# # Four-bank transpose rotation over the MLP's PSUM banks, the MLP layers moved to Gram batches 4 to 7, and a double-buffered `folded`

A Trainium2 kernel in raw Bass, reviewed for correctness before it was run.

## The reference

~~~python
import numpy as np
import jax
import jax.numpy as jnp
def _softmax(x, axis=-1):
    return jax.nn.softmax(x, axis=axis)
def _gelu(x):
    return jax.nn.gelu(x, approximate=True)
def _silu(x):
    return jax.nn.silu(x)
def _sigmoid(x):
    return jax.nn.sigmoid(x)
def _layernorm(x, axis=-1, eps=1e-05):
    m = jnp.mean(x, axis=axis, keepdims=True)
    v = jnp.var(x, axis=axis, keepdims=True)
    return (x - m) / jnp.sqrt(v + eps)
def _scatter_add(tgt, idx, src, axis=0):
    return tgt.at[idx].add(src)
def _segment_sum(src, seg, n):
    return jax.ops.segment_sum(src, seg, n)
kernel_name = 'mk_dlrm_tower_d1_rec_r8_b14fba'
def setup_inputs(seed: int=0):
    np.random.seed(seed)
    _w = jnp.asarray
    def _rec_inputs():
        import jax
        import jax.numpy as jnp
        _tk = jax.random.key(seed)
        dense_ctx = jax.random.normal(jax.random.fold_in(_tk, 190), (2048, 16), jnp.float32)
        ids = jnp.stack([jax.random.randint(jax.random.fold_in(_tk, 200 + f), (2048,), 0, v, jnp.int32) for f, v in enumerate([12500, 12500, 12500, 1250, 12500, 12500, 12500, 125000, 12500, 1250, 1000, 1000, 1250, 1000, 1250, 1250, 1250, 12500, 1000, 12500, 12500, 125000, 1000, 1250, 1000, 1250, 1000, 1000, 12500, 12500, 1000, 12500])], axis=1)
        tbl_0 = 0.05 * jax.random.normal(jax.random.fold_in(_tk, 500 + 0), (12500, 64), jnp.float32)
        tbl_1 = 0.05 * jax.random.normal(jax.random.fold_in(_tk, 500 + 1), (12500, 64), jnp.float32)
        tbl_2 = 0.05 * jax.random.normal(jax.random.fold_in(_tk, 500 + 2), (12500, 64), jnp.float32)
        tbl_3 = 0.05 * jax.random.normal(jax.random.fold_in(_tk, 500 + 3), (1250, 64), jnp.float32)
        tbl_4 = 0.05 * jax.random.normal(jax.random.fold_in(_tk, 500 + 4), (12500, 64), jnp.float32)
        tbl_5 = 0.05 * jax.random.normal(jax.random.fold_in(_tk, 500 + 5), (12500, 64), jnp.float32)
        tbl_6 = 0.05 * jax.random.normal(jax.random.fold_in(_tk, 500 + 6), (12500, 64), jnp.float32)
        tbl_7 = 0.05 * jax.random.normal(jax.random.fold_in(_tk, 500 + 7), (125000, 64), jnp.float32)
        tbl_8 = 0.05 * jax.random.normal(jax.random.fold_in(_tk, 500 + 8), (12500, 64), jnp.float32)
        tbl_9 = 0.05 * jax.random.normal(jax.random.fold_in(_tk, 500 + 9), (1250, 64), jnp.float32)
        tbl_10 = 0.05 * jax.random.normal(jax.random.fold_in(_tk, 500 + 10), (1000, 64), jnp.float32)
        tbl_11 = 0.05 * jax.random.normal(jax.random.fold_in(_tk, 500 + 11), (1000, 64), jnp.float32)
        tbl_12 = 0.05 * jax.random.normal(jax.random.fold_in(_tk, 500 + 12), (1250, 64), jnp.float32)
        tbl_13 = 0.05 * jax.random.normal(jax.random.fold_in(_tk, 500 + 13), (1000, 64), jnp.float32)
        tbl_14 = 0.05 * jax.random.normal(jax.random.fold_in(_tk, 500 + 14), (1250, 64), jnp.float32)
        tbl_15 = 0.05 * jax.random.normal(jax.random.fold_in(_tk, 500 + 15), (1250, 64), jnp.float32)
        tbl_16 = 0.05 * jax.random.normal(jax.random.fold_in(_tk, 500 + 16), (1250, 64), jnp.float32)
        tbl_17 = 0.05 * jax.random.normal(jax.random.fold_in(_tk, 500 + 17), (12500, 64), jnp.float32)
        tbl_18 = 0.05 * jax.random.normal(jax.random.fold_in(_tk, 500 + 18), (1000, 64), jnp.float32)
        tbl_19 = 0.05 * jax.random.normal(jax.random.fold_in(_tk, 500 + 19), (12500, 64), jnp.float32)
        tbl_20 = 0.05 * jax.random.normal(jax.random.fold_in(_tk, 500 + 20), (12500, 64), jnp.float32)
        tbl_21 = 0.05 * jax.random.normal(jax.random.fold_in(_tk, 500 + 21), (125000, 64), jnp.float32)
        tbl_22 = 0.05 * jax.random.normal(jax.random.fold_in(_tk, 500 + 22), (1000, 64), jnp.float32)
        tbl_23 = 0.05 * jax.random.normal(jax.random.fold_in(_tk, 500 + 23), (1250, 64), jnp.float32)
        tbl_24 = 0.05 * jax.random.normal(jax.random.fold_in(_tk, 500 + 24), (1000, 64), jnp.float32)
        tbl_25 = 0.05 * jax.random.normal(jax.random.fold_in(_tk, 500 + 25), (1250, 64), jnp.float32)
        tbl_26 = 0.05 * jax.random.normal(jax.random.fold_in(_tk, 500 + 26), (1000, 64), jnp.float32)
        tbl_27 = 0.05 * jax.random.normal(jax.random.fold_in(_tk, 500 + 27), (1000, 64), jnp.float32)
        tbl_28 = 0.05 * jax.random.normal(jax.random.fold_in(_tk, 500 + 28), (12500, 64), jnp.float32)
        tbl_29 = 0.05 * jax.random.normal(jax.random.fold_in(_tk, 500 + 29), (12500, 64), jnp.float32)
        tbl_30 = 0.05 * jax.random.normal(jax.random.fold_in(_tk, 500 + 30), (1000, 64), jnp.float32)
        tbl_31 = 0.05 * jax.random.normal(jax.random.fold_in(_tk, 500 + 31), (12500, 64), jnp.float32)
        _rk = jax.random.fold_in(_tk, 7)
        W_top1 = 0.0441942 * jax.random.normal(jax.random.fold_in(_tk, 801), (512, 512), jnp.float32)
        W_top2 = 0.0441942 * jax.random.normal(jax.random.fold_in(_tk, 802), (512, 256), jnp.float32)
        W_top3 = 0.0625 * jax.random.normal(jax.random.fold_in(_tk, 803), (256, 1), jnp.float32)
        b_top1 = jnp.zeros((512,), jnp.float32)
        b_top2 = jnp.zeros((256,), jnp.float32)
        return (dense_ctx, ids, tbl_0, tbl_1, tbl_2, tbl_3, tbl_4, tbl_5, tbl_6, tbl_7, tbl_8, tbl_9, tbl_10, tbl_11, tbl_12, tbl_13, tbl_14, tbl_15, tbl_16, tbl_17, tbl_18, tbl_19, tbl_20, tbl_21, tbl_22, tbl_23, tbl_24, tbl_25, tbl_26, tbl_27, tbl_28, tbl_29, tbl_30, tbl_31, W_top1, b_top1, W_top2, b_top2, W_top3)
    dense_ctx, ids, tbl_0, tbl_1, tbl_2, tbl_3, tbl_4, tbl_5, tbl_6, tbl_7, tbl_8, tbl_9, tbl_10, tbl_11, tbl_12, tbl_13, tbl_14, tbl_15, tbl_16, tbl_17, tbl_18, tbl_19, tbl_20, tbl_21, tbl_22, tbl_23, tbl_24, tbl_25, tbl_26, tbl_27, tbl_28, tbl_29, tbl_30, tbl_31, W_top1, b_top1, W_top2, b_top2, W_top3 = _rec_inputs()
    def _L0_rec_setup():
        import jax, jax.numpy as jnp
        import numpy as np
        NUM_FIELDS = 32
        key = jax.random.key(seed)
        x = jax.random.normal(key, (2048, NUM_FIELDS, 64), dtype=jnp.float32)
        return {'x': x}
    _L0_rec_all = _L0_rec_setup()
    _L0_rec_in = {k: v for k, v in _L0_rec_all.items() if k in ()}
    del _L0_rec_all
    return {'dense_ctx': dense_ctx, 'ids': ids, 'tbl_0': tbl_0, 'tbl_1': tbl_1, 'tbl_2': tbl_2, 'tbl_3': tbl_3, 'tbl_4': tbl_4, 'tbl_5': tbl_5, 'tbl_6': tbl_6, 'tbl_7': tbl_7, 'tbl_8': tbl_8, 'tbl_9': tbl_9, 'tbl_10': tbl_10, 'tbl_11': tbl_11, 'tbl_12': tbl_12, 'tbl_13': tbl_13, 'tbl_14': tbl_14, 'tbl_15': tbl_15, 'tbl_16': tbl_16, 'tbl_17': tbl_17, 'tbl_18': tbl_18, 'tbl_19': tbl_19, 'tbl_20': tbl_20, 'tbl_21': tbl_21, 'tbl_22': tbl_22, 'tbl_23': tbl_23, 'tbl_24': tbl_24, 'tbl_25': tbl_25, 'tbl_26': tbl_26, 'tbl_27': tbl_27, 'tbl_28': tbl_28, 'tbl_29': tbl_29, 'tbl_30': tbl_30, 'tbl_31': tbl_31, 'W_top1': W_top1, 'b_top1': b_top1, 'W_top2': W_top2, 'b_top2': b_top2, 'W_top3': W_top3}
def reference(dense_ctx, ids, tbl_0, tbl_1, tbl_2, tbl_3, tbl_4, tbl_5, tbl_6, tbl_7, tbl_8, tbl_9, tbl_10, tbl_11, tbl_12, tbl_13, tbl_14, tbl_15, tbl_16, tbl_17, tbl_18, tbl_19, tbl_20, tbl_21, tbl_22, tbl_23, tbl_24, tbl_25, tbl_26, tbl_27, tbl_28, tbl_29, tbl_30, tbl_31, W_top1, b_top1, W_top2, b_top2, W_top3):
    import jax
    import jax.numpy as jnp
    def _L0_rec_ref(x):
        import jax, jax.numpy as jnp
        import numpy as np
        NUM_FIELDS = 32
        n = x.shape[1]
        gram = jnp.einsum('bnd,bmd->bnm', x, x)
        rows, cols = jnp.triu_indices(n, k=1)
        inner_product = gram[:, rows, cols][..., None]
        return inner_product
    e = jnp.stack([tbl_0[ids[:, 0]], tbl_1[ids[:, 1]], tbl_2[ids[:, 2]], tbl_3[ids[:, 3]], tbl_4[ids[:, 4]], tbl_5[ids[:, 5]], tbl_6[ids[:, 6]], tbl_7[ids[:, 7]], tbl_8[ids[:, 8]], tbl_9[ids[:, 9]], tbl_10[ids[:, 10]], tbl_11[ids[:, 11]], tbl_12[ids[:, 12]], tbl_13[ids[:, 13]], tbl_14[ids[:, 14]], tbl_15[ids[:, 15]], tbl_16[ids[:, 16]], tbl_17[ids[:, 17]], tbl_18[ids[:, 18]], tbl_19[ids[:, 19]], tbl_20[ids[:, 20]], tbl_21[ids[:, 21]], tbl_22[ids[:, 22]], tbl_23[ids[:, 23]], tbl_24[ids[:, 24]], tbl_25[ids[:, 25]], tbl_26[ids[:, 26]], tbl_27[ids[:, 27]], tbl_28[ids[:, 28]], tbl_29[ids[:, 29]], tbl_30[ids[:, 30]], tbl_31[ids[:, 31]]], axis=1)
    z = _L0_rec_ref(e)
    z = z.reshape(z.shape[0], -1)
    h = jnp.concatenate([z, dense_ctx], axis=1)
    h = jnp.maximum(h @ W_top1 + b_top1, 0.0)
    h = jnp.maximum(h @ W_top2 + b_top2, 0.0)
    y = h @ W_top3
    return y
_drawn_inputs = setup_inputs
def setup_inputs(seed=0):
    import zlib
    import numpy as np
    out = dict(_drawn_inputs(seed))
    spreads = {'b_top1': (0.0, 0.1), 'b_top2': (0.0, 0.1)}
    factors = {}
    for name, (base, spread) in spreads.items():
        noise = np.random.default_rng([zlib.crc32(name.encode()), seed]).standard_normal(out[name].shape)
        drawn = base * np.exp(spread * noise) if base else spread * noise
        out[name] = jnp.asarray(drawn.astype(out[name].dtype))
    for name, factor in factors.items():
        out[name] = (out[name] * factor).astype(out[name].dtype)
    return out
~~~

## The kernel before

This version passed the check below.

~~~python
from contextlib import ExitStack
import numpy as np
import concourse.bass as bass
from concourse import mybir
BATCH, FIELDS, DIM, DENSE = 2048, 32, 64, 16
HIDDEN1, HIDDEN2 = 512, 256
P = 128
TILES = 2
SUPER = TILES * P
SUPERS = BATCH // SUPER
HALF = FIELDS // 2
QUAD = P // FIELDS
QUADS = SUPER // QUAD
BATCH_Q = 8
GRAM_BATCHES = QUADS // BATCH_Q
GROUP_F = 4
GROUPS = FIELDS // GROUP_F
CHUNKS = HALF // QUAD
OT1, OT2 = HIDDEN1 // P, HIDDEN2 // P
VOCAB = [12500, 12500, 12500, 1250, 12500, 12500, 12500, 125000, 12500, 1250, 1000, 1000, 1250, 1000, 1250, 1250,
         1250, 12500, 1000, 12500, 12500, 125000, 1000, 1250, 1000, 1250, 1000, 1000, 12500, 12500, 1000, 12500]
LOOKED_UP = sorted(range(FIELDS), key=lambda f: (VOCAB[f], f))[:12]
GATHERED = [f for f in range(FIELDS) if f not in LOOKED_UP]
SLOT_FIELD = LOOKED_UP + GATHERED
UNITS = len(LOOKED_UP)
LOOKED_GROUPS = UNITS // GROUP_F
TP = 125
SPAN = [VOCAB[f] // TP for f in LOOKED_UP]
SPAN_MAX = max(SPAN)
SPAN_AT = [sum(SPAN[:u]) for u in range(UNITS + 1)]
PARTS = 3
RING = 4
PIECES = 4
PIECE = UNITS // PIECES
UNITS_BEFORE = [(UNITS * k // GRAM_BATCHES, UNITS * (k + 1) // GRAM_BATCHES) for k in range(GRAM_BATCHES)][::-1]
UNITS_BEFORE = [(UNITS - b, UNITS - a) for a, b in UNITS_BEFORE]
EMPTY = 2 * GROUPS // 2
GRAM_EMPTY = 2
def slot_meaning():
    pair = {}
    for a in range(FIELDS):
        for b in range(a + 1, FIELDS):
            pair[a, b] = len(pair)
    rows = np.zeros((P, CHUNKS), np.int64)
    second = np.zeros((FIELDS, HALF), np.int32)
    for n in range(FIELDS):
        for j in range(HALF):
            second[n, j] = j <= n if n < HALF else n - HALF < j
            other = HALF + j if second[n, j] else j
            if n == HALF + j:
                row = len(pair) + j
            else:
                row = pair[tuple(sorted((SLOT_FIELD[n], SLOT_FIELD[other])))]
            rows[(j // CHUNKS) * FIELDS + n, j % CHUNKS] = row
    assert sorted(rows.ravel()) == list(range(HIDDEN1))
    return rows, np.tile(second, (QUAD, QUAD))
def build(nc, ids, tables, dense, w1, b1, w2, b2, w3, identity, second, looked_ids, row_numbers, out):
    fp32, i32, bf16, fp16 = mybir.dt.float32, mybir.dt.int32, mybir.dt.bfloat16, mybir.dt.float16
    ALU, ACT, AX = mybir.AluOpType, mybir.ActivationFunctionType, mybir.AxisListType
    ids_v = ids.rearrange("(s t p) f -> s p t f", t=TILES, p=P)
    ctx = ExitStack()
    with ctx:
        def sb(name, shape, dt):
            return ctx.enter_context(nc.sbuf_tensor(name, shape, dt))
        def ps(name, shape, dt):
            return ctx.enter_context(nc.psum_tensor(name, shape, dt))
        def sem(name):
            return ctx.enter_context(nc.semaphore(name))
        index = sb("index", [P, 2, TILES, FIELDS], i32)
        rows = sb("rows", [P, 2, FIELDS, TILES, DIM], fp32)
        emb_t = sb("emb_t", [P, P, FIELDS], fp32)
        folded = sb("folded", [P, QUAD, HALF, QUADS], fp32)
        pairs = sb("pairs", [P, QUAD, CHUNKS, QUADS], fp32)
        h1 = sb("h1", [P, OT1, SUPER], fp32)
        h2 = sb("h2", [P, OT2, SUPER], fp32)
        y = sb("y", [1, BATCH], fp32)
        w1_sb = sb("w1_sb", [P, CHUNKS, HIDDEN1], fp32)
        w2_sb = sb("w2_sb", [P, OT1, HIDDEN2], fp32)
        w3_sb = sb("w3_sb", [P, OT2], fp32)
        b1_sb = sb("b1_sb", [P, OT1], fp32)
        b2_sb = sb("b2_sb", [P, OT2], fp32)
        ident_sb = sb("ident_sb", [P, P], fp32)
        second_sb = sb("second_sb", [P, QUAD * HALF], i32)
        split_sb = sb("split_sb", [TP, SPAN_AT[-1], PARTS, DIM], bf16)
        row_sb = sb("row_sb", [TP, SPAN_AT[-1]], fp32)
        ids32 = sb("ids32", [TP, UNITS, SUPER], i32)
        ids16 = sb("ids16", [TP, UNITS, SUPER], fp16)
        onehot = sb("onehot", [TP, RING, SPAN_MAX, SUPER], bf16)
        spare = [emb_t[0:TP].rearrange("p b f -> p (b f)"), folded[0:TP].rearrange("p i j q -> p (i j q)")]
        per_spare = UNITS // 2
        whole = [spare[u // per_spare][:, (SPAN_AT[u] - SPAN_AT[u - u % per_spare]) * DIM:
                                       (SPAN_AT[u + 1] - SPAN_AT[u - u % per_spare]) * DIM] for u in range(UNITS)]
        residue = [h1[0:TP].rearrange("p o b -> p (o b)"), pairs[0:TP].rearrange("p i j q -> p (i j q)")]
        turn_ps = ps("turn_ps", [P, 2, GROUP_F, P], fp32)
        gram_ps = ps("gram_ps", [P, 2, TILES, BATCH_Q // TILES, 2, QUAD * HALF], fp32)
        mlp_ps = ps("mlp_ps", [P, 2, 2, SUPER], fp32)
        index_loaded = [sem("index_loaded_even"), sem("index_loaded_odd")]
        rows_landed = [[sem(f"rows_landed_{p}_{g}") for g in range(GROUPS)] for p in range(2)]
        weights_loaded = sem("weights_loaded")
        ident_loaded = sem("ident_loaded")
        second_loaded = sem("second_loaded")
        turned = sem("turned")
        turned_by_act = sem("turned_by_act")
        turned_by_dve = sem("turned_by_dve")
        gram_ready = sem("gram_ready")
        first_copied = sem("first_copied")
        second_copied = sem("second_copied")
        pairs_moved = sem("pairs_moved")
        dense_placed = sem("dense_placed")
        layer1_ready = sem("layer1_ready")
        h1_ready = sem("h1_ready")
        layer2_ready = sem("layer2_ready")
        h2_ready = sem("h2_ready")
        layer3_ready = sem("layer3_ready")
        y_ready = sem("y_ready")
        y_stored = sem("y_stored")
        whole_loaded = [sem(f"whole_loaded_{u}") for u in range(UNITS)]
        row_loaded = sem("row_loaded")
        ids32_loaded = sem("ids32_loaded")
        ids_converted = sem("ids_converted")
        high_split = sem("high_split")
        high_taken = sem("high_taken")
        middle_split = sem("middle_split")
        table_split = sem("table_split")
        onehot_ready = sem("onehot_ready")
        lookup_ready = sem("lookup_ready")
        looked_up = sem("looked_up")
        gathers_begun = sem("gathers_begun")
        folds_begun = sem("folds_begun")
        block = ctx.enter_context(nc.Block())
        ids_v = ids.rearrange("(s t p) f -> s p t f", t=TILES, p=P)
        WEIGHTS = 5
        @block.sync
        def _(sp):
            sp.dma_start(index[:, 0], ids_v[0]).then_inc(index_loaded[0], 16)
            sp.dma_start(index[:, 1], ids_v[1]).then_inc(index_loaded[1], 16)
            sp.dma_start(ids32[:], looked_ids[0:1].to_broadcast([TP, UNITS, SUPER])).then_inc(ids32_loaded, 16)
            sp.dma_start(row_sb[:], row_numbers).then_inc(row_loaded, 16)
            for u, f in enumerate(LOOKED_UP):
                sp.dma_start(whole[u], tables[f].rearrange("(p c) d -> p (c d)", p=TP)).then_inc(whole_loaded[u], 16)
            sp.dma_start(ident_sb[:], identity).then_inc(ident_loaded, 16)
            sp.dma_start(second_sb[:], second).then_inc(second_loaded, 16)
            for to, of in ((w1_sb, w1), (b1_sb, b1), (w2_sb, w2), (b2_sb, b2), (w3_sb, w3)):
                sp.dma_start(to[:], of).then_inc(weights_loaded, 16)
            def rearrange_pairs(s):
                sp.wait_ge(second_copied, GRAM_EMPTY + GRAM_BATCHES * (s + 1))
                for i in range(QUAD):
                    for jq in range(QUAD):
                        sp.dma_start(pairs[FIELDS * jq:FIELDS * (jq + 1), i],
                                     folded[FIELDS * i:FIELDS * (i + 1), i, CHUNKS * jq:CHUNKS * (jq + 1), :]
                                     ).then_inc(pairs_moved, 16)
                sp.wait_ge(pairs_moved, 16 * QUAD * QUAD * (s + 1))
                for jj in range(CHUNKS):
                    sp.dma_start(pairs[HALF + jj:P:FIELDS + CHUNKS, :, jj, :],
                                 dense[s].rearrange("(a b) (i q) -> b a i q", b=CHUNKS, i=QUAD)[jj]
                                 ).then_inc(dense_placed, 16)
            def refill_index(s, parity):
                sp.dma_start(index[:, parity], ids_v[s]).then_inc(index_loaded[parity], 16)
            def refill_ids32(s):
                sp.wait_ge(ids_converted, PIECES * s)
                sp.dma_start(ids32[:], looked_ids[bass.ds(s, 1)].to_broadcast([TP, UNITS, SUPER])
                             ).then_inc(ids32_loaded, 16)
            refill_ids32(1)
            with sp.Fori(0, SUPERS // 2 - 1) as pair:
                refill_ids32(2 * pair + 2)
                rearrange_pairs(2 * pair)
                refill_index(2 * pair + 2, 0)
                refill_ids32(2 * pair + 3)
                rearrange_pairs(2 * pair + 1)
                refill_index(2 * pair + 3, 1)
            rearrange_pairs(SUPERS - 2)
            rearrange_pairs(SUPERS - 1)
            sp.wait_ge(y_ready, 1 + SUPERS)
            sp.dma_start(out.rearrange("b o -> o b"), y[:]).then_inc(y_stored, 16)
            sp.wait_ge(y_stored, 16)
        @block.gpsimd
        def _(pool):
            def gather(s, parity, turn):
                pool.wait_ge(index_loaded[parity], 16 * (turn + 1))
                pool.wait_ge(turned_by_act, EMPTY + GROUPS // 2 * (s - 1))
                pool.wait_ge(turned_by_dve, EMPTY + GROUPS // 2 * (s - 1))
                pool.sem_inc(gathers_begun, 1)
                for slot in range(UNITS, FIELDS):
                    f = SLOT_FIELD[slot]
                    for t in range(TILES):
                        nc.gpsimd.indirect_dma_start(
                            rows[:, parity, slot, t, :], None, tables[f][:, :],
                            bass.IndirectOffsetOnAxis(index[:, parity, t, f:f + 1], 0),
                        ).then_inc(rows_landed[parity][slot // GROUP_F], 16)
            with pool.Fori(0, SUPERS // 2) as pair:
                gather(2 * pair, 0, pair)
                gather(2 * pair + 1, 1, pair)
        @block.tensor
        def _(pe):
            def transpose_group(s, parity, turn, g):
                if g == 0:
                    pe.wait_ge(looked_up, UNITS * (s + 1))
                if g >= LOOKED_GROUPS:
                    pe.wait_ge(rows_landed[parity][g], 16 * TILES * GROUP_F * (turn + 1))
                n = GROUPS // 2 * s + g // 2
                pe.wait_ge((turned_by_act, turned_by_dve)[g % 2], EMPTY + n)
                for k in range(GROUP_F):
                    last = nc.tensor.transpose(turn_ps[:, g % 2, k, :],
                                               rows[:, parity, GROUP_F * g + k].rearrange("p t d -> p (t d)"), ident_sb[:])
                last.then_inc(turned, 1)
            def look_up(s, u, first=False):
                n = UNITS * s + u
                if first:
                    pe.wait_ge(table_split, u + 1)
                if u >= 2:
                    pe.wait_ge(looked_up, n - 1)
                elif not first:
                    pe.wait_ge((turned_by_act, turned_by_dve)[u], EMPTY + GROUPS // 2 * s)
                pe.wait_ge(onehot_ready, n + 1)
                for t in range(TILES):
                    for c in range(SPAN[u]):
                        last = nc.tensor.matmul(
                            turn_ps[:, u % 2].rearrange("p k b -> p (k b)")[:, t * PARTS * DIM:(t + 1) * PARTS * DIM],
                            onehot[:, u % RING, c, P * t:P * (t + 1)],
                            split_sb[:, SPAN_AT[u] + c].rearrange("p a d -> p (a d)"),
                            start=(c == 0), stop=(c == SPAN[u] - 1))
                last.then_inc(lookup_ready, 1)
            def gram_batch(s, k):
                pe.wait_ge(second_copied, GRAM_EMPTY + GRAM_BATCHES * s + k - 1)
                for u in range(BATCH_Q):
                    quad = BATCH_Q * k + u
                    t, q = u % TILES, (BATCH_Q * k + u) // TILES
                    e = emb_t[DIM * t:DIM * (t + 1), QUAD * q:QUAD * (q + 1), :]
                    last = nc.tensor.matmul(gram_ps[:, k % 2, t, u // TILES].rearrange("p h ij -> p (h ij)"),
                                            e.rearrange("p b f -> p (b f)"),
                                            e.rearrange("p b (h j) -> p h b j", h=2),
                                            start=True, stop=True)
                last.then_inc(gram_ready, 1)
            def layer1_tile(s, o):
                if o == 0:
                    pe.wait_ge(dense_placed, 16 * CHUNKS * (s + 1))
                if o == OT1 // 2:
                    pe.wait_ge(y_ready, s + 1)
                for jj in range(CHUNKS):
                    last = nc.tensor.matmul(mlp_ps[:, o // 2, o % 2, :], w1_sb[:, jj, P * o:P * (o + 1)],
                                            pairs[:, :, jj, :], start=(jj == 0), stop=(jj == CHUNKS - 1))
                if o % 2:
                    last.then_inc(layer1_ready, 1)
            def layer2(s):
                pe.wait_ge(h1_ready, OT1 * (s + 1))
                for o in range(OT2):
                    for k in range(OT1):
                        last = nc.tensor.matmul(mlp_ps[:, 0, o, :], w2_sb[:, k, P * o:P * (o + 1)], h1[:, k, :],
                                                start=(k == 0), stop=(k == OT1 - 1))
                last.then_inc(layer2_ready, 1)
            def layer3(s):
                pe.wait_ge(h2_ready, OT2 * (s + 1))
                for k in range(OT2):
                    last = nc.tensor.matmul(mlp_ps[0:1, 1, 0, :], w3_sb[:, k:k + 1], h2[:, k, :],
                                            start=(k == 0), stop=(k == OT2 - 1))
                last.then_inc(layer3_ready, 1)
            def step(s, parity, turn, mlp=True, ahead=True):
                for o in range(OT1):
                    transpose_group(s, parity, turn, 2 * o)
                    transpose_group(s, parity, turn, 2 * o + 1)
                    if mlp:
                        layer1_tile(s - 1, o)
                for k in range(GRAM_BATCHES):
                    if ahead:
                        for u in range(*UNITS_BEFORE[k]):
                            look_up(s + 1, u)
                    if k == 0:
                        pe.wait_ge(turned_by_act, EMPTY + GROUPS // 2 * (s + 1))
                        pe.wait_ge(turned_by_dve, EMPTY + GROUPS // 2 * (s + 1))
                    gram_batch(s, k)
                    if mlp and k == 1:
                        layer2(s - 1)
                    if mlp and k == 3:
                        layer3(s - 1)
            for u in range(UNITS):
                look_up(0, u, first=True)
            pe.wait_ge(ident_loaded, 16)
            step(0, 0, 0, mlp=False)
            pe.wait_ge(weights_loaded, 16 * WEIGHTS)
            with pe.Fori(0, SUPERS // 2 - 1) as pair:
                step(2 * pair + 1, 1, pair)
                step(2 * pair + 2, 0, pair + 1)
            step(SUPERS - 1, 1, SUPERS // 2 - 1, ahead=False)
            for o in range(OT1):
                layer1_tile(SUPERS - 1, o)
            layer2(SUPERS - 1)
            layer3(SUPERS - 1)
        def drain_turned(engine, copy, done, s, g):
            engine.wait_ge(turned, GROUPS * s + g + 1)
            copy(emb_t[:, :, GROUP_F * g:GROUP_F * (g + 1)].rearrange("p b f -> p f b"),
                 turn_ps[:, g % 2]).then_inc(done, 1)
        def part(u, which):
            return split_sb[:, SPAN_AT[u]:SPAN_AT[u + 1], which, :]
        def table_rows(u, flat):
            return flat[:, 0:SPAN[u] * DIM].rearrange("p (c d) -> p c d", d=DIM)
        @block.scalar
        def _(act):
            act.sem_inc(turned_by_act, EMPTY)
            def layer1_half(s, half):
                act.wait_ge(layer1_ready, 2 * s + half + 1)
                for o in (2 * half, 2 * half + 1):
                    nc.scalar.activation(h1[:, o, :], mlp_ps[:, half, o % 2, :], ACT.Relu,
                                         bias=b1_sb[:, o:o + 1]).then_inc(h1_ready, 1)
            def convert(s, piece):
                if piece == 0:
                    act.wait_ge(ids32_loaded, 16 * (s + 1))
                us = slice(PIECE * piece, PIECE * (piece + 1))
                nc.scalar.copy(ids16[:, us, :], ids32[:, us, :]).then_inc(ids_converted, 1)
            def layer2_drain(s):
                act.wait_ge(layer2_ready, s + 1)
                for o in range(OT2):
                    nc.scalar.activation(h2[:, o, :], mlp_ps[:, 0, o, :], ACT.Relu,
                                         bias=b2_sb[:, o:o + 1]).then_inc(h2_ready, 1)
            def step(s, mlp=True, ahead=True):
                for half in range(2):
                    for g in (4 * half, 4 * half + 2):
                        drain_turned(act, nc.scalar.copy, turned_by_act, s, g)
                        if ahead and half == 0:
                            convert(s + 1, g // 2)
                    if mlp:
                        layer1_half(s - 1, half)
                for k in range(GRAM_BATCHES):
                    if ahead and k in (1, 2):
                        convert(s + 1, k + 1)
                    act.wait_ge(gram_ready, GRAM_BATCHES * s + k + 1)
                    nc.scalar.copy(folded[:, :, :, BATCH_Q * k:BATCH_Q * (k + 1)].rearrange("p i j (q t) -> p t q (i j)", t=TILES),
                                   gram_ps[:, k % 2, :, :, 0, :]).then_inc(first_copied, 1)
                    if mlp and k == 2:
                        layer2_drain(s - 1)
            def high(u):
                act.wait_ge(whole_loaded[u], 16)
                nc.scalar.copy(part(u, 0), table_rows(u, whole[u])).then_inc(high_split, 1)
            def middle(u):
                act.wait_ge(high_taken, u + 1)
                nc.scalar.copy(part(u, 1), table_rows(u, residue[u % 2])).then_inc(middle_split, 1)
            high(0)
            for piece in range(PIECES):
                convert(0, piece)
            for u in range(UNITS):
                if u + 1 < UNITS:
                    high(u + 1)
                middle(u)
            step(0, mlp=False)
            act.wait_ge(weights_loaded, 16 * WEIGHTS)
            with act.Fori(0, SUPERS // 2 - 1) as pair:
                step(2 * pair + 1)
                step(2 * pair + 2)
            step(SUPERS - 1, ahead=False)
            layer1_half(SUPERS - 1, 0)
            layer1_half(SUPERS - 1, 1)
            layer2_drain(SUPERS - 1)
        @block.vector
        def _(dve):
            dve.sem_inc(turned_by_dve, EMPTY)
            dve.sem_inc(second_copied, GRAM_EMPTY)
            dve.sem_inc(y_ready, 1)
            def layer3_drain(s):
                dve.wait_ge(layer3_ready, s + 1)
                nc.vector.tensor_copy(y[:, bass.ds(s * SUPER, SUPER)].rearrange("o (t q i) -> o i q t", i=QUAD, t=TILES),
                                      mlp_ps[0:1, 1, 0, :].rearrange("o (i q t) -> o i q t", i=QUAD, t=TILES)).then_inc(y_ready, 1)
            def make_onehot(s, u):
                dve.wait_ge(ids_converted, PIECES * s + u // PIECE + 1)
                for c in range(SPAN[u]):
                    last = nc.vector.tensor_scalar(onehot[:, u % RING, c, :], ids16[:, u, :],
                                                   row_sb[:, SPAN_AT[u] + c:SPAN_AT[u] + c + 1], None, ALU.is_equal)
                last.then_inc(onehot_ready, 1)
            def add_parts(s, u, parity):
                dve.wait_ge(lookup_ready, UNITS * s + u + 1)
                nc.vector.reduce_sum(
                    rows[:, parity, u, :, :],
                    turn_ps[:, u % 2].rearrange("p k b -> p (k b)")[:, 0:TILES * PARTS * DIM]
                    .rearrange("p (t a d) -> p t d a", t=TILES, a=PARTS), AX.X).then_inc(looked_up, 1)
            def step(s, parity=0, mlp=True, ahead=True):
                for g in range(1, GROUPS, 2):
                    drain_turned(dve, nc.vector.tensor_copy, turned_by_dve, s, g)
                    if ahead:
                        make_onehot(s + 1, g // 2)
                for k in range(GRAM_BATCHES):
                    if ahead:
                        for u in range(*UNITS_BEFORE[k]):
                            add_parts(s + 1, u, 1 - parity)
                            if u + RING < UNITS:
                                make_onehot(s + 1, u + RING)
                    dve.wait_ge(first_copied, GRAM_BATCHES * s + k + 1)
                    dve.sem_inc(folds_begun, 1)
                    nc.vector.copy_predicated(
                        folded[:, :, :, BATCH_Q * k:BATCH_Q * (k + 1)].rearrange("p i j (q t) -> p t q (i j)", t=TILES),
                        second_sb[:].unsqueeze(1).unsqueeze(1).to_broadcast([P, TILES, BATCH_Q // TILES, QUAD * HALF]),
                        gram_ps[:, k % 2, :, :, 1, :]).then_inc(second_copied, 1)
                    if mlp and k == 4:
                        layer3_drain(s - 1)
            def take_high(u):
                if u >= 2:
                    dve.wait_ge(table_split, u - 1)
                dve.wait_ge(high_split, u + 1)
                nc.vector.tensor_tensor(table_rows(u, residue[u % 2]), table_rows(u, whole[u]), part(u, 0),
                                        ALU.subtract).then_inc(high_taken, 1)
            def low(u):
                dve.wait_ge(middle_split, u + 1)
                nc.vector.tensor_tensor(part(u, 2), table_rows(u, residue[u % 2]), part(u, 1),
                                        ALU.subtract).then_inc(table_split, 1)
            dve.wait_ge(row_loaded, 16)
            take_high(0)
            for u in range(UNITS):
                if u >= RING:
                    add_parts(0, u - RING, 0)
                make_onehot(0, u)
                if u + 1 < UNITS:
                    take_high(u + 1)
                low(u)
            for u in range(UNITS - RING, UNITS):
                add_parts(0, u, 0)
            dve.wait_ge(second_loaded, 16)
            step(0, 0, mlp=False)
            with dve.Fori(0, SUPERS // 2 - 1) as pair:
                step(2 * pair + 1, 1)
                step(2 * pair + 2, 0)
            step(SUPERS - 1, 1, ahead=False)
            layer3_drain(SUPERS - 1)
def kernel(**inputs):
    import concourse.bacc as bacc
    from concourse.bass_utils import run_bass_kernel_spmd
    nc = bacc.Bacc("TRN2", target_bir_lowering=False, num_devices=1)
    arrays = {}
    def given(name, a):
        a = np.ascontiguousarray(a)
        arrays[name] = a
        return nc.dram_tensor(name, a.shape, mybir.dt.from_np(a.dtype), kind="ExternalInput").ap()
    rows, second = slot_meaning()
    x = {k: np.asarray(v) for k, v in inputs.items()}
    ids = given("ids", x["ids"])
    tables = [given(f"tbl_{f}", x[f"tbl_{f}"]) for f in range(FIELDS)]
    dense = given("dense", x["dense_ctx"].reshape(SUPERS, TILES, P // QUAD, QUAD, DENSE).transpose(0, 4, 3, 2, 1)
                  .reshape(SUPERS, DENSE, SUPER))
    w1 = given("w1", x["W_top1"][rows])
    b1 = given("b1", x["b_top1"].reshape(OT1, P).T)
    w2 = given("w2", x["W_top2"].reshape(OT1, P, HIDDEN2).transpose(1, 0, 2))
    b2 = given("b2", x["b_top2"].reshape(OT2, P).T)
    w3 = given("w3", x["W_top3"].reshape(OT2, P).T)
    identity = given("identity", np.eye(P, dtype=np.float32))
    second = given("second", second)
    looked_ids = given("looked_ids", x["ids"][:, LOOKED_UP].reshape(SUPERS, SUPER, UNITS).transpose(0, 2, 1))
    row_numbers = given("row_numbers", np.concatenate(
        [np.arange(TP * n, dtype=np.float32).reshape(TP, n) for n in SPAN], axis=1))
    out = nc.dram_tensor("out", (BATCH, 1), mybir.dt.float32, kind="ExternalOutput").ap()
    build(nc, ids, tables, dense, w1, b1, w2, b2, w3, identity, second, looked_ids, row_numbers, out)
    return run_bass_kernel_spmd(nc, [arrays], core_ids=[0]).results[0]["out"]
~~~

## The change

The change lets the eight transpose groups of a step rotate over four PSUM banks instead of two, borrowing the two `mlp_ps` banks while the MLP does not need them. Layer 1 of the previous step's MLP moves from between the transposes into the Gram loop, and the MLP now runs at Gram batches 4 to 7, so the tensor engine can transpose without stopping. `folded` gets a second half, so that a step can fold while the previous step's pairs are still being moved. Index refills are issued earlier, as soon as the transposes that prove the old indices consumed are done.

~~~diff
--- before.py
+++ after.py
@@ -33,8 +33,9 @@
 PIECES = 4
 PIECE = UNITS // PIECES
 UNITS_BEFORE = [(UNITS * k // GRAM_BATCHES, UNITS * (k + 1) // GRAM_BATCHES) for k in range(GRAM_BATCHES)][::-1]
 UNITS_BEFORE = [(UNITS - b, UNITS - a) for a, b in UNITS_BEFORE]
+LAYER1_BEFORE, LAYER2_BEFORE, LAYER3_BEFORE = (4, 5), 6, 7
 EMPTY = 2 * GROUPS // 2
 GRAM_EMPTY = 2
 def slot_meaning():
     pair = {}
@@ -68,9 +69,9 @@
             return ctx.enter_context(nc.semaphore(name))
         index = sb("index", [P, 2, TILES, FIELDS], i32)
         rows = sb("rows", [P, 2, FIELDS, TILES, DIM], fp32)
         emb_t = sb("emb_t", [P, P, FIELDS], fp32)
-        folded = sb("folded", [P, QUAD, HALF, QUADS], fp32)
+        folded = sb("folded", [P, 2, QUAD, HALF, QUADS], fp32)
         pairs = sb("pairs", [P, QUAD, CHUNKS, QUADS], fp32)
         h1 = sb("h1", [P, OT1, SUPER], fp32)
         h2 = sb("h2", [P, OT2, SUPER], fp32)
         y = sb("y", [1, BATCH], fp32)
@@ -85,16 +86,18 @@
         row_sb = sb("row_sb", [TP, SPAN_AT[-1]], fp32)
         ids32 = sb("ids32", [TP, UNITS, SUPER], i32)
         ids16 = sb("ids16", [TP, UNITS, SUPER], fp16)
         onehot = sb("onehot", [TP, RING, SPAN_MAX, SUPER], bf16)
-        spare = [emb_t[0:TP].rearrange("p b f -> p (b f)"), folded[0:TP].rearrange("p i j q -> p (i j q)")]
+        spare = [emb_t[0:TP].rearrange("p b f -> p (b f)"), folded[0:TP, 1].rearrange("p i j q -> p (i j q)")]
         per_spare = UNITS // 2
         whole = [spare[u // per_spare][:, (SPAN_AT[u] - SPAN_AT[u - u % per_spare]) * DIM:
                                        (SPAN_AT[u + 1] - SPAN_AT[u - u % per_spare]) * DIM] for u in range(UNITS)]
         residue = [h1[0:TP].rearrange("p o b -> p (o b)"), pairs[0:TP].rearrange("p i j q -> p (i j q)")]
         turn_ps = ps("turn_ps", [P, 2, GROUP_F, P], fp32)
         gram_ps = ps("gram_ps", [P, 2, TILES, BATCH_Q // TILES, 2, QUAD * HALF], fp32)
         mlp_ps = ps("mlp_ps", [P, 2, 2, SUPER], fp32)
+        turn_bank = [turn_ps[:, 0], turn_ps[:, 1]] + [
+            mlp_ps[:, h].rearrange("p a b -> p (a b)").rearrange("p (k b) -> p k b", k=GROUP_F) for h in range(2)]
         index_loaded = [sem("index_loaded_even"), sem("index_loaded_odd")]
         rows_landed = [[sem(f"rows_landed_{p}_{g}") for g in range(GROUPS)] for p in range(2)]
         weights_loaded = sem("weights_loaded")
         ident_loaded = sem("ident_loaded")
@@ -141,36 +144,37 @@
             sp.dma_start(ident_sb[:], identity).then_inc(ident_loaded, 16)
             sp.dma_start(second_sb[:], second).then_inc(second_loaded, 16)
             for to, of in ((w1_sb, w1), (b1_sb, b1), (w2_sb, w2), (b2_sb, b2), (w3_sb, w3)):
                 sp.dma_start(to[:], of).then_inc(weights_loaded, 16)
-            def rearrange_pairs(s):
+            def rearrange_pairs(s, parity):
                 sp.wait_ge(second_copied, GRAM_EMPTY + GRAM_BATCHES * (s + 1))
                 for i in range(QUAD):
                     for jq in range(QUAD):
                         sp.dma_start(pairs[FIELDS * jq:FIELDS * (jq + 1), i],
-                                     folded[FIELDS * i:FIELDS * (i + 1), i, CHUNKS * jq:CHUNKS * (jq + 1), :]
+                                     folded[FIELDS * i:FIELDS * (i + 1), parity, i, CHUNKS * jq:CHUNKS * (jq + 1), :]
                                      ).then_inc(pairs_moved, 16)
                 sp.wait_ge(pairs_moved, 16 * QUAD * QUAD * (s + 1))
                 for jj in range(CHUNKS):
                     sp.dma_start(pairs[HALF + jj:P:FIELDS + CHUNKS, :, jj, :],
                                  dense[s].rearrange("(a b) (i q) -> b a i q", b=CHUNKS, i=QUAD)[jj]
                                  ).then_inc(dense_placed, 16)
             def refill_index(s, parity):
+                sp.wait_ge(turned, GROUPS * (s - 1))
                 sp.dma_start(index[:, parity], ids_v[s]).then_inc(index_loaded[parity], 16)
             def refill_ids32(s):
                 sp.wait_ge(ids_converted, PIECES * s)
                 sp.dma_start(ids32[:], looked_ids[bass.ds(s, 1)].to_broadcast([TP, UNITS, SUPER])
                              ).then_inc(ids32_loaded, 16)
             refill_ids32(1)
             with sp.Fori(0, SUPERS // 2 - 1) as pair:
+                refill_index(2 * pair + 2, 0)
                 refill_ids32(2 * pair + 2)
-                rearrange_pairs(2 * pair)
-                refill_index(2 * pair + 2, 0)
+                rearrange_pairs(2 * pair, 0)
+                refill_index(2 * pair + 3, 1)
                 refill_ids32(2 * pair + 3)
-                rearrange_pairs(2 * pair + 1)
-                refill_index(2 * pair + 3, 1)
-            rearrange_pairs(SUPERS - 2)
-            rearrange_pairs(SUPERS - 1)
+                rearrange_pairs(2 * pair + 1, 1)
+            rearrange_pairs(SUPERS - 2, 0)
+            rearrange_pairs(SUPERS - 1, 1)
             sp.wait_ge(y_ready, 1 + SUPERS)
             sp.dma_start(out.rearrange("b o -> o b"), y[:]).then_inc(y_stored, 16)
             sp.wait_ge(y_stored, 16)
         @block.gpsimd
@@ -191,17 +195,20 @@
                 gather(2 * pair, 0, pair)
                 gather(2 * pair + 1, 1, pair)
         @block.tensor
         def _(pe):
-            def transpose_group(s, parity, turn, g):
+            def transpose_group(s, parity, turn, g, mlp):
                 if g == 0:
                     pe.wait_ge(looked_up, UNITS * (s + 1))
                 if g >= LOOKED_GROUPS:
                     pe.wait_ge(rows_landed[parity][g], 16 * TILES * GROUP_F * (turn + 1))
-                n = GROUPS // 2 * s + g // 2
-                pe.wait_ge((turned_by_act, turned_by_dve)[g % 2], EMPTY + n)
+                if g == 3 and mlp:
+                    pe.wait_ge(y_ready, s)
+                if g >= 4:
+                    pe.wait_ge((turned_by_act, turned_by_dve)[g % 2],
+                               EMPTY + GROUPS // 2 * s + g // 2 - 1)
                 for k in range(GROUP_F):
-                    last = nc.tensor.transpose(turn_ps[:, g % 2, k, :],
+                    last = nc.tensor.transpose(turn_bank[g % 4][:, k, :],
                                                rows[:, parity, GROUP_F * g + k].rearrange("p t d -> p (t d)"), ident_sb[:])
                 last.then_inc(turned, 1)
             def look_up(s, u, first=False):
                 n = UNITS * s + u
@@ -209,9 +216,9 @@
                     pe.wait_ge(table_split, u + 1)
                 if u >= 2:
                     pe.wait_ge(looked_up, n - 1)
                 elif not first:
-                    pe.wait_ge((turned_by_act, turned_by_dve)[u], EMPTY + GROUPS // 2 * s)
+                    pe.wait_ge((turned_by_act, turned_by_dve)[u], EMPTY + GROUPS // 2 * s - 1)
                 pe.wait_ge(onehot_ready, n + 1)
                 for t in range(TILES):
                     for c in range(SPAN[u]):
                         last = nc.tensor.matmul(
@@ -254,25 +261,25 @@
                     last = nc.tensor.matmul(mlp_ps[0:1, 1, 0, :], w3_sb[:, k:k + 1], h2[:, k, :],
                                             start=(k == 0), stop=(k == OT2 - 1))
                 last.then_inc(layer3_ready, 1)
             def step(s, parity, turn, mlp=True, ahead=True):
-                for o in range(OT1):
-                    transpose_group(s, parity, turn, 2 * o)
-                    transpose_group(s, parity, turn, 2 * o + 1)
-                    if mlp:
-                        layer1_tile(s - 1, o)
+                for g in range(GROUPS):
+                    transpose_group(s, parity, turn, g, mlp)
                 for k in range(GRAM_BATCHES):
                     if ahead:
                         for u in range(*UNITS_BEFORE[k]):
                             look_up(s + 1, u)
                     if k == 0:
                         pe.wait_ge(turned_by_act, EMPTY + GROUPS // 2 * (s + 1))
                         pe.wait_ge(turned_by_dve, EMPTY + GROUPS // 2 * (s + 1))
+                    if mlp and k in LAYER1_BEFORE:
+                        for o in range(OT1 // 2):
+                            layer1_tile(s - 1, OT1 // 2 * LAYER1_BEFORE.index(k) + o)
+                    if mlp and k == LAYER2_BEFORE:
+                        layer2(s - 1)
+                    if mlp and k == LAYER3_BEFORE:
+                        layer3(s - 1)
                     gram_batch(s, k)
-                    if mlp and k == 1:
-                        layer2(s - 1)
-                    if mlp and k == 3:
-                        layer3(s - 1)
             for u in range(UNITS):
                 look_up(0, u, first=True)
             pe.wait_ge(ident_loaded, 16)
             step(0, 0, 0, mlp=False)
@@ -287,9 +294,9 @@
             layer3(SUPERS - 1)
         def drain_turned(engine, copy, done, s, g):
             engine.wait_ge(turned, GROUPS * s + g + 1)
             copy(emb_t[:, :, GROUP_F * g:GROUP_F * (g + 1)].rearrange("p b f -> p f b"),
-                 turn_ps[:, g % 2]).then_inc(done, 1)
+                 turn_bank[g % 4]).then_inc(done, 1)
         def part(u, which):
             return split_sb[:, SPAN_AT[u]:SPAN_AT[u + 1], which, :]
         def table_rows(u, flat):
             return flat[:, 0:SPAN[u] * DIM].rearrange("p (c d) -> p c d", d=DIM)
@@ -310,24 +317,24 @@
                 act.wait_ge(layer2_ready, s + 1)
                 for o in range(OT2):
                     nc.scalar.activation(h2[:, o, :], mlp_ps[:, 0, o, :], ACT.Relu,
                                          bias=b2_sb[:, o:o + 1]).then_inc(h2_ready, 1)
-            def step(s, mlp=True, ahead=True):
+            def step(s, parity, mlp=True, ahead=True):
                 for half in range(2):
                     for g in (4 * half, 4 * half + 2):
                         drain_turned(act, nc.scalar.copy, turned_by_act, s, g)
                         if ahead and half == 0:
                             convert(s + 1, g // 2)
-                    if mlp:
-                        layer1_half(s - 1, half)
                 for k in range(GRAM_BATCHES):
+                    if mlp and k in LAYER1_BEFORE:
+                        layer1_half(s - 1, LAYER1_BEFORE.index(k))
+                    if mlp and k == LAYER2_BEFORE:
+                        layer2_drain(s - 1)
                     if ahead and k in (1, 2):
                         convert(s + 1, k + 1)
                     act.wait_ge(gram_ready, GRAM_BATCHES * s + k + 1)
-                    nc.scalar.copy(folded[:, :, :, BATCH_Q * k:BATCH_Q * (k + 1)].rearrange("p i j (q t) -> p t q (i j)", t=TILES),
+                    nc.scalar.copy(folded[:, parity, :, :, BATCH_Q * k:BATCH_Q * (k + 1)].rearrange("p i j (q t) -> p t q (i j)", t=TILES),
                                    gram_ps[:, k % 2, :, :, 0, :]).then_inc(first_copied, 1)
-                    if mlp and k == 2:
-                        layer2_drain(s - 1)
             def high(u):
                 act.wait_ge(whole_loaded[u], 16)
                 nc.scalar.copy(part(u, 0), table_rows(u, whole[u])).then_inc(high_split, 1)
             def middle(u):
@@ -339,14 +346,14 @@
             for u in range(UNITS):
                 if u + 1 < UNITS:
                     high(u + 1)
                 middle(u)
-            step(0, mlp=False)
+            step(0, 0, mlp=False)
             act.wait_ge(weights_loaded, 16 * WEIGHTS)
             with act.Fori(0, SUPERS // 2 - 1) as pair:
-                step(2 * pair + 1)
-                step(2 * pair + 2)
-            step(SUPERS - 1, ahead=False)
+                step(2 * pair + 1, 1)
+                step(2 * pair + 2, 0)
+            step(SUPERS - 1, 1, ahead=False)
             layer1_half(SUPERS - 1, 0)
             layer1_half(SUPERS - 1, 1)
             layer2_drain(SUPERS - 1)
         @block.vector
@@ -369,9 +376,9 @@
                 nc.vector.reduce_sum(
                     rows[:, parity, u, :, :],
                     turn_ps[:, u % 2].rearrange("p k b -> p (k b)")[:, 0:TILES * PARTS * DIM]
                     .rearrange("p (t a d) -> p t d a", t=TILES, a=PARTS), AX.X).then_inc(looked_up, 1)
-            def step(s, parity=0, mlp=True, ahead=True):
+            def step(s, parity, mlp=True, ahead=True):
                 for g in range(1, GROUPS, 2):
                     drain_turned(dve, nc.vector.tensor_copy, turned_by_dve, s, g)
                     if ahead:
                         make_onehot(s + 1, g // 2)
@@ -380,16 +387,16 @@
                         for u in range(*UNITS_BEFORE[k]):
                             add_parts(s + 1, u, 1 - parity)
                             if u + RING < UNITS:
                                 make_onehot(s + 1, u + RING)
+                    if mlp and k == LAYER3_BEFORE:
+                        layer3_drain(s - 1)
                     dve.wait_ge(first_copied, GRAM_BATCHES * s + k + 1)
                     dve.sem_inc(folds_begun, 1)
                     nc.vector.copy_predicated(
-                        folded[:, :, :, BATCH_Q * k:BATCH_Q * (k + 1)].rearrange("p i j (q t) -> p t q (i j)", t=TILES),
+                        folded[:, parity, :, :, BATCH_Q * k:BATCH_Q * (k + 1)].rearrange("p i j (q t) -> p t q (i j)", t=TILES),
                         second_sb[:].unsqueeze(1).unsqueeze(1).to_broadcast([P, TILES, BATCH_Q // TILES, QUAD * HALF]),
                         gram_ps[:, k % 2, :, :, 1, :]).then_inc(second_copied, 1)
-                    if mlp and k == 4:
-                        layer3_drain(s - 1)
             def take_high(u):
                 if u >= 2:
                     dve.wait_ge(table_split, u - 1)
                 dve.wait_ge(high_split, u + 1)
~~~

## The check

The check is the build for the chip, then a run in the instruction-level simulator with its race detector on. The run must end, and the outputs must be finite and agree with the reference within bounds. The ways it can end:

A. it passes
B. a data race: two accesses to the same memory (SBUF, PSUM or DRAM) that nothing orders, a PSUM bank conflict among them
C. a semaphore race: a wait that different increments can meet, or an increment or clear that is not ordered with a wait and can change what the wait sees
D. deadlock or hang: instructions wait on each other for ever, whether the build finds the cycle, the simulator stops, or the run times out
E. NaN or inf turns up in an output or on the way
F. wrong values: finite, but they differ from the reference by more than the check allows
G. a read of memory that was never written or still holds another tile's data, or an access out of bounds
H. the build refuses the kernel: no space, an operand or instruction that the hardware rules do not allow, or a check of the builder such as low-precision accumulation
I. the chip stops the program with an error

## The review, before the run

**Borrowed banks.** `turn_bank[g % 4]` puts groups 2 and 6 in `mlp_ps[:, 0]` and groups 3 and 7 in `mlp_ps[:, 1]`. Each reuse was checked in turn.
- Groups 4 to 7 wait for `EMPTY + GROUPS // 2 * s + g // 2 - 1`. For g=4 and 5 this is 8+4s+1, so groups 0 and 1 are drained. For g=6 and 7 it is 8+4s+2, so groups 2 and 3 are drained.
- Groups 0 and 1 follow `looked_up >= 12(s+1)`, so every lookup has left the turn banks.
- Group 2 has no wait of its own. The last user of its bank is `layer2(s-2)`. `layer3(s-2)`, earlier on PE, waited `h2_ready`, so ACT had finished reading. Before step 1 the last user is group 6 of step 0, covered by the k=0 wait.
- Group 3 waits `y_ready >= s`. The count starts at 1 and `layer3_drain(s-2)` raises it to s. At s=1 the initial 1 suffices.
- `layer1_tile` runs at k=4 and 5. The k=0 waits on both `turned_by_*` semaphores at 8+4(s+1) have already drained groups 6 and 7.
- `layer2` waits `h1_ready` before overwriting bank 0. The same wait protects `layer3`'s write to bank 1.

**Relaxed lookup wait.** `look_up(s+1, 0/1)` waits for 8+4(s+1)-1 = 8+4s+3. That is three drains per engine, so groups 4 and 5, the last users of the turn banks, are out. Groups 6 and 7 may still be draining, but from other banks.

**`folded`.** This place deserves the least trust, because layer 1 no longer precedes the step's first fold.
- Step s+2 rewrites the half that `rearrange_pairs(s)` reads. SP waits `pairs_moved` before placing dense rows. PE waits `dense_placed >= 64(s+1)` in step s+1 at k=4. ACT waits `layer1_ready` after that, and DVE follows ACT through `first_copied`. The order is closed.
- The parity arguments agree on SP, ACT and DVE: step 0 uses 0, odd steps 1, even steps 0, step 7 uses 1.
- The staged tables now occupy half 1, first rewritten in step 1, long after `take_high`. Units 6 to 11 need 54·64 = 3456 of 4096 elements.

**`pairs`, `h1`, `h2`.** `rearrange_pairs(s)` waits for the eighth fold of step s, whose Gram follows `layer1_tile(s-1)` on PE. `h1` is rewritten after ACT has waited `layer2_ready` for its last reader. `h2` is rewritten after ACT has seen Gram 7 of the preceding step, which follows `layer3`.

**`index`.** `refill_index(s)` waits `turned >= 8(s-1)`, all groups of step s-2. Groups 3 to 7 of that step waited `rows_landed`, so every gather using the old indices has finished. Only PE increments `turned`. Refills cover steps 2 to 7.

**Deadlock.**
- SP's wait at 8(2p+1) needs only step 2p's transposes, whose ids and indices were issued earlier.
- `refill_ids32(2p+2)` needs `convert(2p+1)`, which ends at k=2 of step 2p. It precedes the conversion in step 2p+1 that needs it.
- PE and ACT take layer 1, layer 2 and Gram in the same order: halves at k=4 and 5, layer 2 at 6. Layer 3 and its drain both precede batch 7's Gram and fold.
- Lookups 6 and 7 at k=4 need units 4 and 5 summed, which DVE does at k=2 and k=3. The onehots they need are made at k=1 and k=2.
- The tail balances: `y_ready` ends at 9, which SP awaits.

**Space and shapes.** SBUF comes to about 192,440 bytes per partition, below the roughly 208 KiB usable figure in the Trainium skill's "SBUF — State Buffer". PSUM stays at 2+4+2 = 8 banks. The borrowed view is `[P, 4, 128]`, matching the drain; integer-indexing `parity` leaves the old ranks.

**PSUM bits and numerics.** Accumulation groups in a bank remain sequential, each opened with `start`. A later start clears written bits, not finished data. The arithmetic is unchanged, and no read precedes its first write.

Chances: A 90%, B 4%, C 1%, D 2%, E 0.5%, F 1%, G 0.5%, H 1%, I 0%.
Forecast: A

## The result

The version passed the check.

## An earlier try

An earlier version of this change deadlocked:

~~~text
DeadlockException: Deadlock detected!
simulate(): machine quiescent with 23 timeline(s) still parked — deadlock:
  core 0 I-1145: parked on DeviceAcquire { device: Engine { engine: PE, component: WAIT_STAGE }, role: OTHER, parts: DeviceParts { mask: 65535, mode: 0 } }
  core 0 I-1145: parked on SemWait { wait: SyncWait { sync_type: semaphore, id: 134, ant_name: Some("y_ready"), wait_mode: sem_ge_reg, wait_value: None, wait_reg: Some("PE_tmp_1122") }, receive_overhead_ns: 29 }
  core 0 I-1146: parked on DeviceAcquire { device: Engine { engine: PE, component: WAIT_STAGE }, role: OTHER, parts: DeviceParts { mask: 65535, mode: 0 } }
  core 0 I-1147: parked on DeviceAcquire { device: Engine { engine: PE, component: WAIT_STAGE }, role: OTHER, parts: DeviceParts { mask: 65535, mode: 0 } }
  core 0 I-1148: parked on DeviceAcquire { device: Engine { engine: PE, component: WAIT_STAGE }, role: OTHER, parts: DeviceParts { mask: 65535, mode: 0 } }
  core 0 I-2298: parked on SemWait { wait: SyncWait { sync_type: semaphore, id: 121, ant_name: Some("turned"), wait_mode: sem_ge_reg, wait_value: None, wait_reg: Some("Activation_tmp_2295") }, receive_overhead_ns: 8 }
[cut]
~~~

From that version to this one:

~~~diff
--- before.py
+++ after.py
@@ -70,7 +70,7 @@
         index = sb("index", [P, 2, TILES, FIELDS], i32)
         rows = sb("rows", [P, 2, FIELDS, TILES, DIM], fp32)
         emb_t = sb("emb_t", [P, P, FIELDS], fp32)
-        folded = sb("folded", [P, QUAD, HALF, QUADS], fp32)
+        folded = sb("folded", [P, 2, QUAD, HALF, QUADS], fp32)
         pairs = sb("pairs", [P, QUAD, CHUNKS, QUADS], fp32)
         h1 = sb("h1", [P, OT1, SUPER], fp32)
         h2 = sb("h2", [P, OT2, SUPER], fp32)
@@ -87,7 +87,7 @@
         ids32 = sb("ids32", [TP, UNITS, SUPER], i32)
         ids16 = sb("ids16", [TP, UNITS, SUPER], fp16)
         onehot = sb("onehot", [TP, RING, SPAN_MAX, SUPER], bf16)
-        spare = [emb_t[0:TP].rearrange("p b f -> p (b f)"), folded[0:TP].rearrange("p i j q -> p (i j q)")]
+        spare = [emb_t[0:TP].rearrange("p b f -> p (b f)"), folded[0:TP, 1].rearrange("p i j q -> p (i j q)")]
         per_spare = UNITS // 2
         whole = [spare[u // per_spare][:, (SPAN_AT[u] - SPAN_AT[u - u % per_spare]) * DIM:
                                        (SPAN_AT[u + 1] - SPAN_AT[u - u % per_spare]) * DIM] for u in range(UNITS)]
@@ -145,12 +145,12 @@
             sp.dma_start(second_sb[:], second).then_inc(second_loaded, 16)
             for to, of in ((w1_sb, w1), (b1_sb, b1), (w2_sb, w2), (b2_sb, b2), (w3_sb, w3)):
                 sp.dma_start(to[:], of).then_inc(weights_loaded, 16)
-            def rearrange_pairs(s):
+            def rearrange_pairs(s, parity):
                 sp.wait_ge(second_copied, GRAM_EMPTY + GRAM_BATCHES * (s + 1))
                 for i in range(QUAD):
                     for jq in range(QUAD):
                         sp.dma_start(pairs[FIELDS * jq:FIELDS * (jq + 1), i],
-                                     folded[FIELDS * i:FIELDS * (i + 1), i, CHUNKS * jq:CHUNKS * (jq + 1), :]
+                                     folded[FIELDS * i:FIELDS * (i + 1), parity, i, CHUNKS * jq:CHUNKS * (jq + 1), :]
                                      ).then_inc(pairs_moved, 16)
                 sp.wait_ge(pairs_moved, 16 * QUAD * QUAD * (s + 1))
                 for jj in range(CHUNKS):
@@ -168,12 +168,12 @@
             with sp.Fori(0, SUPERS // 2 - 1) as pair:
                 refill_index(2 * pair + 2, 0)
                 refill_ids32(2 * pair + 2)
-                rearrange_pairs(2 * pair)
+                rearrange_pairs(2 * pair, 0)
                 refill_index(2 * pair + 3, 1)
                 refill_ids32(2 * pair + 3)
-                rearrange_pairs(2 * pair + 1)
-            rearrange_pairs(SUPERS - 2)
-            rearrange_pairs(SUPERS - 1)
+                rearrange_pairs(2 * pair + 1, 1)
+            rearrange_pairs(SUPERS - 2, 0)
+            rearrange_pairs(SUPERS - 1, 1)
             sp.wait_ge(y_ready, 1 + SUPERS)
             sp.dma_start(out.rearrange("b o -> o b"), y[:]).then_inc(y_stored, 16)
             sp.wait_ge(y_stored, 16)
@@ -196,13 +196,13 @@
                 gather(2 * pair + 1, 1, pair)
         @block.tensor
         def _(pe):
-            def transpose_group(s, parity, turn, g):
+            def transpose_group(s, parity, turn, g, mlp):
                 if g == 0:
                     pe.wait_ge(looked_up, UNITS * (s + 1))
                 if g >= LOOKED_GROUPS:
                     pe.wait_ge(rows_landed[parity][g], 16 * TILES * GROUP_F * (turn + 1))
-                if g == 3:
-                    pe.wait_ge(y_ready, s + 1)
+                if g == 3 and mlp:
+                    pe.wait_ge(y_ready, s)
                 if g >= 4:
                     pe.wait_ge((turned_by_act, turned_by_dve)[g % 2],
                                EMPTY + GROUPS // 2 * s + g // 2 - 1)
@@ -263,7 +263,7 @@
                 last.then_inc(layer3_ready, 1)
             def step(s, parity, turn, mlp=True, ahead=True):
                 for g in range(GROUPS):
-                    transpose_group(s, parity, turn, g)
+                    transpose_group(s, parity, turn, g, mlp)
                 for k in range(GRAM_BATCHES):
                     if ahead:
                         for u in range(*UNITS_BEFORE[k]):
@@ -318,7 +318,7 @@
                 for o in range(OT2):
                     nc.scalar.activation(h2[:, o, :], mlp_ps[:, 0, o, :], ACT.Relu,
                                          bias=b2_sb[:, o:o + 1]).then_inc(h2_ready, 1)
-            def step(s, mlp=True, ahead=True):
+            def step(s, parity, mlp=True, ahead=True):
                 for half in range(2):
                     for g in (4 * half, 4 * half + 2):
                         drain_turned(act, nc.scalar.copy, turned_by_act, s, g)
@@ -332,7 +332,7 @@
                     if ahead and k in (1, 2):
                         convert(s + 1, k + 1)
                     act.wait_ge(gram_ready, GRAM_BATCHES * s + k + 1)
-                    nc.scalar.copy(folded[:, :, :, BATCH_Q * k:BATCH_Q * (k + 1)].rearrange("p i j (q t) -> p t q (i j)", t=TILES),
+                    nc.scalar.copy(folded[:, parity, :, :, BATCH_Q * k:BATCH_Q * (k + 1)].rearrange("p i j (q t) -> p t q (i j)", t=TILES),
                                    gram_ps[:, k % 2, :, :, 0, :]).then_inc(first_copied, 1)
             def high(u):
                 act.wait_ge(whole_loaded[u], 16)
@@ -347,12 +347,12 @@
                 if u + 1 < UNITS:
                     high(u + 1)
                 middle(u)
-            step(0, mlp=False)
+            step(0, 0, mlp=False)
             act.wait_ge(weights_loaded, 16 * WEIGHTS)
             with act.Fori(0, SUPERS // 2 - 1) as pair:
-                step(2 * pair + 1)
-                step(2 * pair + 2)
-            step(SUPERS - 1, ahead=False)
+                step(2 * pair + 1, 1)
+                step(2 * pair + 2, 0)
+            step(SUPERS - 1, 1, ahead=False)
             layer1_half(SUPERS - 1, 0)
             layer1_half(SUPERS - 1, 1)
             layer2_drain(SUPERS - 1)
@@ -377,7 +377,7 @@
                     rows[:, parity, u, :, :],
                     turn_ps[:, u % 2].rearrange("p k b -> p (k b)")[:, 0:TILES * PARTS * DIM]
                     .rearrange("p (t a d) -> p t d a", t=TILES, a=PARTS), AX.X).then_inc(looked_up, 1)
-            def step(s, parity=0, mlp=True, ahead=True):
+            def step(s, parity, mlp=True, ahead=True):
                 for g in range(1, GROUPS, 2):
                     drain_turned(dve, nc.vector.tensor_copy, turned_by_dve, s, g)
                     if ahead:
@@ -393,7 +393,7 @@
                     dve.wait_ge(first_copied, GRAM_BATCHES * s + k + 1)
                     dve.sem_inc(folds_begun, 1)
                     nc.vector.copy_predicated(
-                        folded[:, :, :, BATCH_Q * k:BATCH_Q * (k + 1)].rearrange("p i j (q t) -> p t q (i j)", t=TILES),
+                        folded[:, parity, :, :, BATCH_Q * k:BATCH_Q * (k + 1)].rearrange("p i j (q t) -> p t q (i j)", t=TILES),
                         second_sb[:].unsqueeze(1).unsqueeze(1).to_broadcast([P, TILES, BATCH_Q // TILES, QUAD * HALF]),
                         gram_ps[:, k % 2, :, :, 1, :]).then_inc(second_copied, 1)
             def take_high(u):
~~~

## Why

**The borrowed bank and `y_ready`.** The earlier try decides this place. It held `if g == 3:` with `pe.wait_ge(y_ready, s + 1)`.

`y_ready` starts at 1, and `layer3_drain(s')` raises it to s'+2, so s+1 needs `layer3_drain(s - 1)`. In PE's stream for step s, the group-3 transpose comes first. `layer3(s - 1)`, which that drain waits for, comes later, at Gram batch 7.

At s=0 the initial 1 meets the wait. At s=1 the wait asks for 2, and only PE's own later `layer3(0)` can lead to it. PE therefore waits for itself. The dump fits: PE is parked on `y_ready` with a register value, as a wait inside the loop would have, and ACT is parked on `turned`.

The passing version waits `pe.wait_ge(y_ready, s)`. Layer 3 of step s-2 was the last MLP use of that bank, and its drain brings the count to 1+(s-2)+1 = s. The wait is exactly strong enough and can be met.

**`folded`.** In the old kernel ACT ran `layer1_half(s - 1, half)` before the first fold of step s. That implied `dense_placed`, and so that the pair moves were over.

Layer 1 now runs at batches 4 and 5. Folds 0 to 3 of step s follow the MLP of step s-2 but not that of step s-1, so `rearrange_pairs(s - 1)` may still be reading. Two halves match that lag. Step s+2 rewrites the half of step s after ACT's `layer1_half(s, …)` in step s+1, which follows `dense_placed` and `pairs_moved`. DVE follows ACT through `first_copied`.

The impossible wait would have given this order for a single buffer, had it been satisfiable. Lowering it to s with one `folded` would leave a race (not run).

**Group 2.** It has no wait of its own. Its bank's last MLP user is `layer2(s-2)`. `layer3(s-2)`, earlier on PE, waits `h2_ready`, so ACT has read the bank out.

**Lookup banks.** `EMPTY + GROUPS // 2 * s - 1` leaves one drain per engine outstanding, that of groups 6 and 7. Groups 4 and 5, the last in the turn banks, are drained. With `- 2` the lookups could overwrite them (not run).

**MLP inside the Gram loop.** On PE, layer 2 and layer 3 precede Gram batches 6 and 7. ACT's `layer2_drain` comes before its wait for batch 6, and DVE's `layer3_drain` before its wait for fold 7. If ACT placed `layer2_drain` after its wait for batch 7, PE's layer 3 would wait on `h2_ready` ahead of that same batch, and both would stop (not run).

**`index`.** The refill moved ahead of `rearrange_pairs`, losing the order that its `second_copied` wait gave. `sp.wait_ge(turned, GROUPS * (s - 1))` restores it: all transposes of step s-2 are done, and groups 3 to 7 of them waited `rows_landed`. Without that line the refill could overwrite indices still in use (not run).

**Not settled.** The two versions differ in both the wait and `folded`. By the count above, the earlier run stopped in the transposes of step 1, before that step's first fold. The need for the second half therefore rests on reading the code. The other waits are the same in both, and no timing is shown.

## On a chip

No chip run is shown, so whether the four-bank rotation is faster there is open. The Trainium skill's "PSUM — Partial Sum Buffer" says that two engines on one bank and quadrant at once raise a collision error and can corrupt data. That PE, ACT and DVE never meet in the borrowed banks rests on the semaphores in the code and on the simulator's race detector.

## The review in hindsight

The forecast was right. The step that decided the hardest place was "Group 3 waits `y_ready >= s`. The count starts at 1 and `layer3_drain(s-2)` raises it to s." It counted the threshold against the last real user of the bank and checked s=1, the trip in which the earlier try stopped.

The review also chose well in calling `folded` the place that deserves the least trust, and it named the reason: layer 1 no longer precedes the first fold. It then followed the reuse from `pairs_moved` through `dense_placed` and `layer1_ready` to `first_copied`.

One thin spot is "no read precedes its first write", which is stated without a count. The run bears it out.

## What to carry to other kernels

When work is moved later in an engine's stream, recount every wait on its result: a threshold can be one that only the same engine's later instruction can meet, as `y_ready` at s+1 was in the earlier try. Check the first trip in which initial increments no longer cover the wait. Then ask which buffers were safe only because the moved work used to run first, and give each a new wait or another copy that matches the lag, and trace what orders the reuse of that copy.
